# A change to a kernel

A Trainium2 kernel in Tile. Each change is traced through the code before it is run; then its result is given, and at the end why.

## The inputs

From the reference program:

~~~python
kernel_name = 'mk_seq_preln_d1_jaxref_r8_9670b2'
~~~

The reference program's inputs, by name, type and shape:

~~~text
L0_attn_x: float32 [16, 256, 128]
L0_attn_Wq: float32 [128, 128]
L0_attn_Wk: float32 [128, 128]
L0_attn_Wv: float32 [128, 128]
L0_attn_Wo: float32 [128, 128]
L0_ffn_Wqkv: float32 [6, 128, 3072]
L0_ffn_q_scale: float32 [6, 64]
L0_ffn_k_scale: float32 [6, 64]
L0_ffn_Wo: float32 [6, 1024, 128]
L0_ffn_ln_g: float32 [6, 128]
L0_ffn_ln_b: float32 [6, 128]
L0_ffn_W1: float32 [6, 128, 682]
L0_ffn_b1: float32 [6, 682]
L0_ffn_W2: float32 [6, 341, 128]
L0_ffn_b2: float32 [6, 128]
~~~

## The kernel

This version passes the check below.

~~~python
from contextlib import ExitStack
import concourse.bass as bass
import concourse.tile as tile
from concourse import mybir
from concourse._compat import with_exitstack
F32 = mybir.dt.float32
BF16 = mybir.dt.bfloat16
I32 = mybir.dt.int32
AF = mybir.ActivationFunctionType
ALU = mybir.AluOpType
AX = mybir.AxisListType
PSUM = bass.MemoryType.PSUM
NSEQ, S, E = 16, 256, 128
DEPTH = 6
HEADS = 16
DH = 64
INNER = HEADS * DH
NCH = INNER // 128
NG = HEADS // 4
WIN = 32
DI = 341
DI_PARTS = [(0, 128), (128, 128), (256, 85)]
NEG = -1.0e30
NEG2 = -(2.0**80)
C_ID, C_CEN, C_BLK, C_MEAN, C_POW = 0, 128, 256, 320, 321
C_CAUS, C_ONE, C_MASK = 325, 1349, 1350
C_ALL = 2374
V_G, V_B, V_B2, V_B1, V_QK = 0, 1, 2, 3, 9
V_ALL = 13
@with_exitstack
def tile_transformer(
    ctx: ExitStack,
    tc: tile.TileContext,
    x: bass.AP,
    wq: bass.AP,
    wk: bass.AP,
    wv: bass.AP,
    wo: bass.AP,
    f_wqkv: bass.AP,
    f_wo: bass.AP,
    f_w1: bass.AP,
    f_w2: bass.AP,
    f_vecs: bass.AP,
    consts: bass.AP,
    tables: bass.AP,
    out: bass.AP,
):
    nc = tc.nc
    P = 128
    const = ctx.enter_context(tc.tile_pool(name="const", bufs=1))
    cst = const.tile([P, C_CAUS], F32, name="cst")
    nc.sync.dma_start(cst, consts[:, 0:C_CAUS])
    ident = cst[:, C_ID : C_ID + 128]
    center = cst[:, C_CEN : C_CEN + 128]
    blk = [cst[:, C_BLK + 32 * k : C_BLK + 32 * k + 32] for k in range(2)]
    mean1 = cst[:, C_MEAN : C_MEAN + 1]
    mhalf = cst[:, C_POW : C_POW + 4]
    vecs = const.tile([P, DEPTH, V_ALL], F32, name="vecs")
    ident_b = const.tile([P, P], BF16, name="ident_b")
    nc.vector.tensor_copy(ident_b, ident)
    mask_b = const.tile([P, 2, 512], BF16, name="mask_b")
    qks = const.tile([P, DEPTH, 2, 2], F32, name="qks")
    yT = [const.tile([P, 2 * S], F32, name=f"yT_{b}") for b in range(NSEQ // 2)]
    def rsqrt(dst, src):
        n = dst.shape[-1]
        nc.gpsimd.tensor_tensor(dst, src, mhalf[:, :n], ALU.pow)
    last = {}
    engines = {e.engine for e in (nc.tensor, nc.vector, nc.scalar, nc.gpsimd)}
    def in_order(traced, pinned):
        for i in nc.cur_bb.bb.instructions[traced:]:
            if i.engine not in engines:
                continue
            if pinned and i.engine in last:
                tc.add_manual_dep(
                    i,
                    last[i.engine],
                    mybir.DependencyInfo(mybir.DependencyClass.NoSync, mybir.DependencyReason.DATA),
                    reason="in_order",
                )
            last[i.engine] = i.name
    with ExitStack() as st:
        wpool = st.enter_context(tc.tile_pool(name="w1", bufs=1))
        p4 = st.enter_context(tc.tile_pool(name="s1p4", bufs=4))
        p2 = st.enter_context(tc.tile_pool(name="s1p2", bufs=2))
        epool = st.enter_context(tc.tile_pool(name="w1e", bufs=1))
        e2 = st.enter_context(tc.tile_pool(name="s1e2", bufs=2))
        e3 = st.enter_context(tc.tile_pool(name="s1e3", bufs=3))
        ps_a = st.enter_context(tc.tile_pool(name="ps_a", bufs=6, space=PSUM))
        ps_b = st.enter_context(tc.tile_pool(name="ps_b", bufs=2, space=PSUM))
        def psum_b(name):
            return ps_b.tile([P, 512], F32, tag="b", name=name)
        x1 = [wpool.tile([P, 2, E], F32, name=f"x1_{s}") for s in range(NSEQ)]
        nc.sync.dma_start(x1[0], x[0].rearrange("(t p) e -> p t e", p=P))
        cst1 = epool.tile([P, C_ALL - C_CAUS], F32, name="cst1")
        nc.sync.dma_start(cst1, consts[:, C_CAUS:])
        one8 = cst1[:, C_ONE - C_CAUS : C_ONE - C_CAUS + 1]
        causal_b = epool.tile([P, 2, 4, P], BF16, name="causal_b")
        nc.vector.tensor_copy(causal_b, cst1[:, 0:1024].rearrange("p (a r n) -> p a r n", a=2, r=4))
        wq_sb = epool.tile([P, 512], F32, name="wq_sb")
        wk_sb = epool.tile([P, 512], F32, name="wk_sb")
        wv_sb = wpool.tile([P, E], F32, name="wv_sb")
        wo_sb = wpool.tile([P, E], F32, name="wo_sb")
        nc.scalar.dma_start(wq_sb, wq)
        nc.scalar.dma_start(wk_sb, wk)
        nc.scalar.dma_start(wv_sb, wv)
        nc.scalar.dma_start(wo_sb, wo)
        for s in range(1, NSEQ):
            nc.sync.dma_start(x1[s], x[s].rearrange("(t p) e -> p t e", p=P))
        nc.scalar.dma_start(vecs, f_vecs)
        for k in range(2):
            for half in range(2):
                for quarter in range(4):
                    r = 32 * quarter
                    col = V_QK + 2 * k + (half + quarter) % 2
                    nc.gpsimd.tensor_copy(qks[r : r + 32, :, k, half], vecs[r : r + 32, :, col])
        nc.gpsimd.tensor_copy(
            mask_b.rearrange("p a n -> p (a n)"), cst1[:, C_MASK - C_CAUS : C_MASK - C_CAUS + 1024]
        )
        vaug = [wpool.tile([P, 2, 16, 32], F32, name=f"vaug_{i}") for i in range(3)]
        for va in vaug:
            nc.gpsimd.memset(va, 0.0)
            nc.gpsimd.memset(va[:, :, :, 8:9], 1.0)
        tops = [epool.tile([P, 2, 4, 4, 32], F32, name=f"tops_{i}") for i in range(2)]
        for m in tops:
            nc.gpsimd.memset(m, 0.0)
        xns1, xnT1, q4s, k4s, q5s, exs1, o1s, ons, oTs, part = ({} for _ in range(10))
        def normed(s, tag):
            src = x1[s]
            stats = p4.tile([P, 2, 6], F32, tag="stats", name=f"st_{tag}{s}")
            mv = p4.tile([P, 2, 2], F32, tag="mv", name=f"mv_{tag}{s}")
            for t in range(2):
                nc.vector.bn_stats(stats[:, t, :], src[:, t, :])
                nc.vector.bn_aggr(mv[:, t, :], stats[:, t, :])
            var = p4.tile([P, 2], F32, tag="var", name=f"var_{tag}{s}")
            nc.vector.tensor_scalar(var, mv[:, :, 1], 1e-5, None, ALU.add)
            rstd = p4.tile([P, 2], F32, tag="rstd", name=f"rstd_{tag}{s}")
            rsqrt(rstd, var)
            xn = p2.tile([P, 2, E], F32, tag=f"xn{tag}", name=f"xn_{tag}{s}")
            for t in range(2):
                nc.gpsimd.tensor_scalar(
                    xn[:, t, :], src[:, t, :], mv[:, t, 0:1], rstd[:, t : t + 1], ALU.subtract, ALU.mult
                )
            xns1[s, tag] = xn
        def turned(s, tag):
            xn = xns1.pop((s, tag))
            if tag == "a":
                dst = xnT1[s] = p2.tile([P, S], F32, tag="xnT", name=f"xnT_{s}")
            else:
                dst = yT[s // 2][:, (s % 2) * S : (s % 2 + 1) * S]
            ps = psum_b(f"lnT_{tag}{s}")
            for t in range(2):
                nc.tensor.transpose(ps[:, t * P : (t + 1) * P], xn[:, t, :], ident)
            if tag == "a":
                nc.vector.tensor_copy(dst, ps[:, :S])
            else:
                nc.scalar.copy(dst, ps[:, :S])
        def project_qk(s, of_q):
            if of_q:
                dst = q4s[s] = e2.tile([P, 4, S], F32, tag="q4", name=f"q4_{s}")
            else:
                dst = k4s[s] = e3.tile([P, 4, S], F32, tag="k4", name=f"k4_{s}")
            w = wq_sb if of_q else wk_sb
            for gg in range(2):
                ps = psum_b(f"qk1_{s}").rearrange("p (g n) -> p g n", g=2)
                for g in range(2):
                    c = (2 * gg + g) * P
                    nc.tensor.matmul(ps[:, g, :], w[:, c : c + P], xnT1[s], start=True, stop=True)
                d = dst[:, 2 * gg : 2 * gg + 2]
                if of_q:
                    nc.scalar.copy(d, ps)
                else:
                    nc.vector.tensor_scalar(d, ps, one8, None, ALU.add)
        def project_v1(s):
            xnT = xnT1.pop(s)
            ps = psum_b(f"v1_{s}")
            for t in range(2):
                nc.tensor.matmul(ps[:, t * P : (t + 1) * P], xnT[:, t * P : (t + 1) * P], wv_sb, start=True, stop=True)
            nc.scalar.copy(
                vaug[s % 3][:, :, :, 0:8], ps[:, :S].rearrange("p (t h d) -> p t h d", t=2, d=8)
            )
        BLOCKS = ((0, 0), (1, 0), (1, 1))
        def round_of(name, down, across, a, b, masked):
            ps = [ps_a.tile([P, 512], F32, tag="a", name=f"{name}_{i}") for i in range(4)]
            if masked is not None:
                for r in range(4):
                    for i in range(4):
                        row = slice(32 * i, 32 * i + 32)
                        nc.tensor.matmul(
                            ps[i][32 * r : 32 * r + 32, :],
                            ident_b[row, row],
                            causal_b[row, masked, r].unsqueeze(1).to_broadcast([32, 4, P]),
                            start=True, stop=False, skip_group_check=True,
                        )
            for g in range(4):
                for i in range(4):
                    r = slice(32 * i, 32 * i + 32)
                    nc.tensor.matmul(
                        ps[i][:, g * P : (g + 1) * P],
                        a[r, g, down * P : (down + 1) * P],
                        b[r, g, across * P : (across + 1) * P],
                        start=masked is None,
                        stop=True,
                        skip_group_check=True,
                    )
            return ps
        def largest(s, rd):
            top = tops[s % 2]
            bq, bk = BLOCKS[rd]
            ps = round_of(f"sc1_{s}_{rd}", bq, bk, q4s[s], k4s[s], 0 if bq == bk else None)
            if rd:
                part[rd] = p2.tile([P, 4, 4], F32, tag=f"part{rd}", name=f"part_{s}_{rd}")
            for i in range(4):
                dst = part[rd][:, i, :] if rd else top[:, 0, :, i, 8]
                nc.vector.tensor_reduce(dst, ps[i].rearrange("p (g n) -> p g n", g=4), AX.X, ALU.max)
            if rd == 2:
                nc.vector.tensor_tensor(
                    top[:, 1, :, :, 8].rearrange("p g i -> p i g"), part[1], part[2], ALU.max
                )
        def lower(s):
            q4 = q4s.pop(s)
            q5 = q5s[s] = e2.tile([P, 4, S], F32, tag="q5", name=f"q5_{s}")
            for gg in range(2):
                ps = psum_b(f"mT_{s}_{gg}").rearrange("p (g n) -> p g n", g=2)
                for g in range(2):
                    for t in range(2):
                        nc.tensor.transpose(
                            ps[:, g, t * P : (t + 1) * P],
                            tops[s % 2][:, t, 2 * gg + g].rearrange("p i d -> p (i d)"),
                            ident,
                        )
                h = slice(2 * gg, 2 * gg + 2)
                nc.vector.tensor_tensor(q5[:, h], q4[:, h], ps, ALU.subtract)
        def weights(s, rd):
            bq, bk = BLOCKS[rd]
            ps = round_of(f"st1_{s}_{rd}", bk, bq, k4s[s], q5s[s], 1 if bq == bk else None)
            ex = exs1[s, rd] = p2.tile([P, 4, 4, P], F32, tag=f"ex1{rd}", name=f"ex1_{s}_{rd}")
            for i in range(4):
                nc.scalar.activation(
                    ex[:, i].rearrange("p g n -> p (g n)"), ps[i], AF.Exp, scale=float(8.0**-0.5)
                )
        def values(s, gg):
            va = vaug[s % 3]
            if gg == 0:
                o1s[s] = p2.tile([P, 4, S], F32, tag="o1", name=f"o1_{s}")
            ps = psum_b(f"po1_{s}_{gg}").rearrange("p (g n) -> p g n", g=2)
            for g in range(2):
                for rd, (bq, bk) in enumerate(BLOCKS):
                    for i in range(4):
                        nc.tensor.matmul(
                            ps[32 * i : 32 * i + 32, g, bq * P : (bq + 1) * P],
                            va[:, bk, 8 * gg + 4 * g + i, :],
                            exs1[s, rd][:, i, 2 * gg + g, :],
                            start=(bk == 0),
                            stop=(bk == bq),
                            skip_group_check=True,
                        )
            nc.scalar.copy(o1s[s][:, 2 * gg : 2 * gg + 2, :], ps)
        def divide(s):
            o_ = o1s.pop(s)
            on_ = ons[s] = p2.tile([P, 2, 16, 8], F32, tag="on", name=f"on_{s}")
            for t in range(2):
                ps = psum_b(f"ot1_{s}_{t}")
                for g in range(4):
                    nc.tensor.transpose(ps[:, g * P : (g + 1) * P], o_[:, g, t * P : (t + 1) * P], ident)
                ps = ps.rearrange("p (h d) -> p h d", d=32)
                rec = p4.tile([P, 16], F32, tag="rec1", name=f"rec1_{s}_{t}")
                nc.vector.reciprocal(rec, ps[:, :, 8])
                nc.vector.tensor_tensor(
                    on_[:, t], ps[:, :, 0:8], rec.unsqueeze(2).to_broadcast([P, 16, 8]), ALU.mult
                )
        def join(s):
            on_ = ons.pop(s)
            oT = oTs[s] = p2.tile([P, S], F32, tag="oT1", name=f"oT1_{s}")
            ps = psum_b(f"oT1_{s}")
            for t in range(2):
                nc.tensor.transpose(
                    ps[:, t * P : (t + 1) * P], on_[:, t].rearrange("p h d -> p (h d)"), ident
                )
            nc.scalar.copy(oT, ps[:, :S])
        def finish(s):
            oT = oTs.pop(s)
            ps = psum_b(f"pr1_{s}")
            for t in range(2):
                c = slice(t * P, (t + 1) * P)
                nc.tensor.matmul(ps[:, c], oT[:, c], wo_sb, start=True, stop=True)
            nc.vector.tensor_tensor(
                x1[s], ps[:, :S].rearrange("p (t e) -> p t e", t=2), x1[s], ALU.add
            )
            nc.sync.dma_start(out[s].rearrange("(t p) e -> p t e", p=P), x1[s])
        def on(s, f, *a):
            if 0 <= s < NSEQ:
                f(s, *a)
        for s in range(-3, NSEQ + 3):
            traced = len(nc.cur_bb.bb.instructions)
            on(s, largest, 0)
            on(s - 2, values, 0)
            on(s - 2, values, 1)
            on(s - 1, weights, 0)
            on(s - 2, divide)
            on(s + 2, turned, "a")
            on(s - 3, normed, "b")
            on(s, largest, 1)
            on(s + 1, project_qk, True)
            on(s - 1, weights, 1)
            on(s + 1, project_qk, False)
            on(s + 3, normed, "a")
            on(s, largest, 2)
            on(s + 1, project_v1)
            on(s - 2, join)
            on(s - 3, turned, "b")
            on(s - 1, weights, 2)
            on(s, lower)
            on(s - 2, finish)
            in_order(traced, True)
    with ExitStack() as st:
        p4 = st.enter_context(tc.tile_pool(name="p4", bufs=4))
        wpool = st.enter_context(tc.tile_pool(name="w2", bufs=1))
        p1 = st.enter_context(tc.tile_pool(name="p1", bufs=1))
        p2 = st.enter_context(tc.tile_pool(name="p2", bufs=2))
        p3 = st.enter_context(tc.tile_pool(name="p3", bufs=3))
        e2 = st.enter_context(tc.tile_pool(name="e2", bufs=2))
        e6 = st.enter_context(tc.tile_pool(name="e6", bufs=6))
        f5 = st.enter_context(tc.tile_pool(name="f5", bufs=5))
        f4 = st.enter_context(tc.tile_pool(name="f4", bufs=4))
        f2 = st.enter_context(tc.tile_pool(name="f2", bufs=2))
        fpool = st.enter_context(tc.tile_pool(name="f1", bufs=1))
        ps_o = st.enter_context(tc.tile_pool(name="ps_o", bufs=4, space=PSUM))
        ps_s = st.enter_context(tc.tile_pool(name="ps_s", bufs=2, space=PSUM))
        def psum2(name):
            return ps_s.tile([P, 2, 512], F32, tag="s", name=name)
        def psum1(name):
            return ps_o.tile([P, 512], F32, tag="o", name=name)
        vn = [wpool.tile([P, 2, NG, 2, DH], F32, name=f"vn_{u}") for u in range(2)]
        vs = [wpool.tile([P, 2, NG, 2, DH], F32, name=f"vs_{u}") for u in range(2)]
        def block(r, h):
            return 4 * (r // 2) + 2 * h + r % 2
        W = {}
        def load_qk(l, g):
            w = fpool.tile([P, 2, 2, P], F32, tag=f"wqk{g}", name=f"wqk_{l}_{g}")
            src = f_wqkv[l][:, : 2 * INNER].rearrange("p (k h t d) -> p k t h d", k=2, t=2, d=32)
            for k in range(2):
                for t in range(2):
                    nc.sync.dma_start(
                        w[:, k, t, :].rearrange("p (i d) -> p i d", d=32), src[:, k, t, 4 * g : 4 * g + 4, :]
                    )
            W["qk", g] = w
        def load_tables(l):
            ab = f2.tile([P, 2, 2, 2, S], F32, tag="ab", name=f"ab_{l}")
            nc.sync.dma_start(ab.rearrange("p k f t n -> p (k f t) n"), tables)
            for k in range(2):
                nc.gpsimd.tensor_tensor(
                    ab[:, k],
                    ab[:, k],
                    qks[:, l, k, :].unsqueeze(1).unsqueeze(3).to_broadcast([P, 2, 2, S]),
                    ALU.mult,
                )
            W["ab", l] = ab
        def load_v(l):
            W["v"] = wpool.tile([P, 2, NG, 2, DH], F32, tag="wv", name=f"wv_{l}")
            src = f_wqkv[l][:, 2 * INNER :].rearrange("p (g u y) -> p u g y", g=NG, u=2)
            for u in range(2):
                nc.sync.dma_start(W["v"][:, u].rearrange("p g x d -> p g (x d)"), src[:, u])
        def load_out(l):
            w = wpool.tile([P, 2, 4, E], F32, tag="wout", name=f"wout_{l}")
            for x in range(2):
                for g in range(2):
                    nc.sync.dma_start(
                        w[64 * x : 64 * x + 64, g],
                        f_wo[l].rearrange("(g x i d) e -> g x d i e", g=2, x=2, i=4, d=DH)[g, x],
                    )
            W["out"] = w
        def load_glu(l):
            w1 = wpool.tile([P, 2 * DI], F32, tag="w1", name=f"w1_{l}")
            nc.sync.dma_start(w1, f_w1[l])
            w2 = wpool.tile([P, 3, E], F32, tag="w2", name=f"w2_{l}")
            for i, (a, n) in enumerate(DI_PARTS):
                nc.sync.dma_start(w2[:n, i, :], f_w2[l][a : a + n, :])
            W["1"], W["2"] = w1, w2
        xs, sq2s, t12s, sq, tq, us, rn, kbs, ao, sims, exs, aTs, pos, xns, hs = ({} for _ in range(15))
        def shifted(dst, s):
            y = yT[s // 2][:, (s % 2) * S : (s % 2 + 1) * S]
            nc.gpsimd.tensor_copy(dst[0:64, :], y[0:64, :])
            nc.gpsimd.memset(dst[64:128, 0:1], 0.0)
            nc.gpsimd.tensor_copy(dst[64:128, 1:S], y[64:128, 0 : S - 1])
        def shift(n):
            xs[n] = f4.tile([P, S], F32, tag="xs", name=f"xs_{n}")
            shifted(xs[n], n % NSEQ)
        def proj_qk(n, g, k):
            l, s = divmod(n, NSEQ)
            if s == 0 and k == 0:
                load_qk(l, g)
                if g == 0:
                    load_tables(l)
            if k == 0:
                sq2s[n, g] = e2.tile([P, 2, 2, S], F32, tag="sq2", name=f"sq2_{n}_{g}")
                t12s[n, g] = e2.tile([P, 2, 2, 2, S], F32, tag="t12", name=f"t12_{n}_{g}")
            sq2, t12 = sq2s[n, g], t12s[n, g]
            ps = psum1(f"qk_{n}_{g}_{k}")
            for t in range(2):
                nc.tensor.matmul(ps[:, t * S : t * S + S], W["qk", g][:, k, t, :], xs[n], start=True, stop=True)
            nc.scalar.activation(sq2[:, k].rearrange("p t n -> p (t n)"), ps, AF.Square)
            nc.vector.tensor_tensor(
                t12[:, k].rearrange("p f t n -> p f (t n)"),
                ps.unsqueeze(1).to_broadcast([P, 2, 2 * S]),
                W["ab", l][:, k].rearrange("p f t n -> p f (t n)"),
                ALU.mult,
            )
            if k == 1:
                sq[n, g] = f5.tile([P, 2, S], F32, tag="sq", name=f"sq_{n}_{g}")
                tq[n, g] = e6.tile([P, 2, 2, S], F32, tag="tq", name=f"tq_{n}_{g}")
                nc.gpsimd.tensor_tensor(sq[n, g], sq2[:, :, 0, :], sq2[:, :, 1, :], ALU.add)
                for t in range(2):
                    nc.gpsimd.tensor_tensor(tq[n, g][:, t], t12[:, :, 0, t, :], t12[:, :, 1, 1 - t, :], ALU.add)
        def norms(n):
            ps = psum1(f"n_{n}")
            for k in range(2):
                for g in range(NG):
                    nc.tensor.matmul(
                        ps[32 * g : 32 * g + 32, :S], blk[k], sq[n, g][:, k], start=(k == 0), stop=(k == 1)
                    )
            n2 = p2.tile([P, 2, 2, 64], F32, tag="n2", name=f"n2_{n}")
            nc.scalar.copy(n2, ps[:, :S].rearrange("p (a h m) -> p h a m", a=2, h=2))
            return n2
        def roots(n, n2):
            ps = psum1(f"nT_{n}").rearrange("p (h g m) -> p h g m", h=4, g=4)
            for h in range(2):
                nc.tensor.transpose(
                    ps[:, h].rearrange("p g m -> p (g m)"), n2[:, h].rearrange("p a m -> p (a m)"), ident
                )
            x = p2.tile([P, 2, NG, 8], F32, tag="nx", name=f"nx_{n}")
            nc.vector.tensor_scalar(x, ps[:, 0:2, :, 0:8], 1e-24, None, ALU.max)
            y = p3.tile([P, 2, NG, 8], F32, tag="rn", name=f"rn_{n}")
            x_, y_ = (v.rearrange("p h g m -> p (h g m)") for v in (x, y))
            nc.vector.tensor_scalar(y_.bitcast(I32), x_.bitcast(I32), -0.5, 1597463007.0, ALU.mult, ALU.add)
            for _ in range(3):
                z = p4.tile([P, 64], F32, tag="nz", name=f"nz_{n}")
                nc.vector.tensor_tensor(z, x_, y_, ALU.mult)
                nc.vector.scalar_tensor_tensor(z, z, -0.5, y_, ALU.mult, ALU.mult)
                nc.vector.scalar_tensor_tensor(y_, z, 1.5, y_, ALU.add, ALU.mult)
            rn[n] = y
            kb = p1.tile([P, 2, NG, P], F32, tag="kb", name=f"kb_{n}")
            nc.gpsimd.tensor_copy(
                kb.rearrange("p h g (i d) -> p (h g) i d", d=32),
                y.rearrange("p h g m -> p (h g) m")[:, :, 4:8].unsqueeze(3).to_broadcast([P, 8, 4, 32]),
            )
            kbs[n] = kb
        def spread_k(n, j):
            ps = bcs[n, j] = psum1(f"bc_{n}_{j}").rearrange("p (g n) -> p g n", g=2)
            for g in range(2):
                for h in range(2):
                    nc.tensor.transpose(
                        ps[:, g].rearrange("p (a h m) -> p h a m", a=2, h=2)[:, h], kbs[n][:, h, 2 * j + g, :], ident
                    )
        def norm_k(n, j):
            if j == 0:
                for u in range(2):
                    us[n, u] = p3.tile([P, NG, 2, S], F32, tag="us", name=f"us_{n}_{u}")
            ps = bcs.pop((n, j))
            for a in range(2):
                g = 2 * j + a
                t4 = tq.pop((n, g))
                k = t4[:, :, 1]
                nc.vector.tensor_tensor(k, k, ps[:, a].unsqueeze(1).to_broadcast([P, 2, S]), ALU.mult)
                for u in range(2):
                    nc.sync.dma_start(us[n, u][:, g], t4[64 * u : 64 * u + 64])
        def proj_v(n, u, c):
            l, s = divmod(n, NSEQ)
            if u == 0 and c == 0 and s == 0:
                load_v(l)
            ps = psum1(f"v_{n}_{u}_{c}")
            nc.tensor.matmul(
                ps, xs[n][:, P * c : P * c + P], W["v"][:, u].rearrange("p g x d -> p (g x d)"), start=True, stop=True
            )
            v, w = vn[u], vs[u]
            if n == 0 and c == 0:
                nc.gpsimd.memset(w[0:WIN, 0], 0.0)
            nc.scalar.copy(v[:, c].rearrange("p g x d -> p (g x d)"), ps)
            nc.sync.dma_start(w[WIN:P, c], v[0 : P - WIN, c])
            if c == 0:
                nc.sync.dma_start(w[0:WIN, 1], v[P - WIN : P, 0])
        def masks(n, u):
            ps = sims[n, u] = psum2(f"sim_{n}_{u}")
            for r in range(4):
                for x in range(2):
                    w = 2 * x + r % 2
                    row = slice(32 * w, 32 * w + 32)
                    nc.tensor.matmul(
                        ps[WIN * r : WIN * r + WIN, x, :],
                        ident_b[row, row],
                        mask_b[row, 0 if r == 0 else 1, :],
                        start=True,
                        stop=False,
                        skip_group_check=True,
                    )
        def sim(n, u, g):
            ps, qk = sims[n, u], us[n, u]
            for h in range(2):
                for r in range(4):
                    c = block(r, h)
                    first = WIN if c == 0 else 0
                    col = 128 * g + 64 * h
                    for x in range(2):
                        part = slice(64 * x, 64 * x + 64)
                        nc.tensor.matmul(
                            ps[WIN * r : WIN * r + WIN, x, col + first : col + 64],
                            qk[part, g, 0, WIN * c : WIN * c + WIN],
                            qk[part, g, 1, WIN * (c - 1) + first : WIN * (c + 1)],
                            start=False,
                            stop=True,
                            skip_group_check=True,
                        )
        def soften(n, i):
            ps = sims[n, i // 2][:, i % 2]
            sm = p3.tile([P, NG, 2, 64], F32, tag="sm", name=f"sm_{n}_{i}")
            nc.vector.tensor_tensor(
                sm,
                ps.rearrange("p (g h k) -> p g h k", g=NG, h=2),
                rn[n].rearrange("p h g m -> p g h m")[:, :, :, i].unsqueeze(3).to_broadcast([P, NG, 2, 64]),
                ALU.mult,
            )
            seg = sm.rearrange("p g h k -> p (g h) k")
            mx = p4.tile([P, 8], F32, tag="mx", name=f"mx_{n}_{i}")
            nc.vector.tensor_reduce(mx, seg, AX.X, ALU.max)
            nc.gpsimd.tensor_tensor(seg, seg, mx.unsqueeze(2).to_broadcast([P, 8, 64]), ALU.subtract)
            sms[n, i] = sm
        def power(n, i):
            sm = sms.pop((n, i))
            ex = p4.tile([P, NG, P], F32, tag="ex", name=f"ex_{n}_{i}")
            nc.scalar.activation(ex.rearrange("p g k -> p (g k)"), sm.rearrange("p g h k -> p (g h k)"), AF.Exp)
            exs[n, i] = ex
        def share(n, i):
            seg = exs[n, i].rearrange("p g (h k) -> p (g h) k", h=2)
            rec = p4.tile([P, 8], F32, tag="rec", name=f"rec_{n}_{i}")
            nc.vector.tensor_reduce(rec, seg, AX.X, ALU.add)
            nc.vector.reciprocal(rec, rec)
            on = nc.vector if i == 1 else nc.gpsimd
            on.tensor_tensor(seg, seg, rec.unsqueeze(2).to_broadcast([P, 8, 64]), ALU.mult)
        def attn_T(n, i):
            ex = exs.pop((n, i))
            ps = psum1(f"aT_{n}_{i}").rearrange("p (g n) -> p g n", g=NG)
            for g in range(NG):
                nc.tensor.transpose(ps[:, g, :], ex[:, g], ident)
            aT = p3.tile([P, NG, P], F32, tag="aT", name=f"aT_{n}_{i}")
            nc.scalar.copy(aT, ps)
            aTs[n, i] = aT
        def attn_v(n, i):
            aT = aTs.pop((n, i))
            u, x = divmod(i, 2)
            if x == 0:
                pos[n, u] = psum2(f"po_{n}_{u}").rearrange("p h (x g m) -> p h x g m", x=2, g=2)
                ao[n, u] = p1.tile([P, 2, 2, 2, P], F32, tag=f"ao{u}", name=f"ao_{n}_{u}")
            po = pos[n, u]
            for g in range(2):
                for r in range(4):
                    v = (vs, vn)[r % 2][u]
                    for y in range(2):
                        for h in range(2):
                            nc.tensor.matmul(
                                po[DH * y : DH * y + DH, h, x, g, WIN * r : WIN * r + WIN],
                                v[64 * h : 64 * h + 64, r // 2, 2 * g + y, x, :],
                                aT[64 * h : 64 * h + 64, 2 * g + y, WIN * r : WIN * r + WIN],
                                start=True,
                                stop=True,
                                skip_group_check=True,
                            )
            nc.scalar.copy(ao[n, u][:, x], po[:, :, x])
        def project_out(n, u):
            l, s = divmod(n, NSEQ)
            if s == 0 and u == 0:
                load_out(l)
            a = ao.pop((n, u))
            ps = psum1(f"wo_{n}_{u}")
            for j in range(4):
                g, x = divmod(j, 2)
                nc.tensor.matmul(
                    ps[:, :S].rearrange("p (h m) -> p h m", h=2), W["out"][:, g, 2 * u + x, :], a[:, x, :, g, :],
                    start=(j == 0), stop=(j == 3)
                )
            y = yT[s // 2][:, (s % 2) * S : (s % 2 + 1) * S].rearrange("p (a h m) -> p h a m", a=2, h=2)
            nc.vector.tensor_tensor(y, ps[:, :S].rearrange("p (h a m) -> p h a m", h=2, a=2), y, ALU.add)
        x2s, bcs, sms = {}, {}, {}
        def glu_shift(m):
            b = m % 8
            x2 = x2s[m] = p1.tile([P, 2 * S], F32, tag="gl", name=f"x2_{m}")
            for i in range(2):
                shifted(x2[:, i * S : (i + 1) * S], 2 * b + i)
        def glu_center(m):
            x2 = x2s.pop(m)
            ps = psum1(f"cen_{m}")
            nc.tensor.matmul(ps, center, x2, start=True, stop=True)
            sq2 = p1.tile([P, 2 * S], F32, tag="h1", name=f"fsq_{m}")
            nc.scalar.activation(sq2, ps, AF.Square)
            xc = p1.tile([P, 2 * S], F32, tag="h2", name=f"xc_{m}")
            nc.scalar.copy(xc, ps)
            xns[m] = sq2, xc
        def glu_var(m):
            sq2, xc = xns[m]
            pv = psum1(f"pv_{m}")
            for t in range(4):
                nc.tensor.matmul(pv[:, t : t + 1], sq2[:, t * P : (t + 1) * P], mean1, start=True, stop=True)
            var = p4.tile([P, 4], F32, tag="var", name=f"var_{m}")
            nc.vector.tensor_scalar(var, pv[:, :4], 1e-5, None, ALU.add)
            rstd = p4.tile([P, 4], F32, tag="rstd", name=f"rstd_{m}")
            rsqrt(rstd, var)
            xns[m] = rstd, xc
        def glu_norm(m):
            l = m // 8
            rstd, xc = xns[m]
            ps = psum1(f"rs_{m}")
            for t in range(4):
                nc.tensor.matmul(
                    ps[:, t * P : (t + 1) * P],
                    rstd[:, t : t + 1].to_broadcast([P, P]),
                    ident,
                    start=True,
                    stop=True,
                    is_transpose=True,
                )
            xn = p1.tile([P, 2 * S], F32, tag="xn", name=f"xn_{m}")
            nc.vector.tensor_tensor(xn, ps, xc, ALU.mult)
            nc.gpsimd.tensor_scalar(xn, xn, vecs[:, l, V_G : V_G + 1], vecs[:, l, V_B : V_B + 1], ALU.mult, ALU.add)
            xns[m] = xn
        def glu_part(mm, i):
            l = mm // 8
            if mm % 8 == 0 and i == 0:
                load_glu(l)
            xn = xns[mm]
            a, m = DI_PARTS[i]
            pg, ph = psum1(f"hg_{mm}_{i}"), psum1(f"ha_{mm}_{i}")
            nc.tensor.matmul(pg[:m], W["1"][:, DI + a : DI + a + m], xn, start=True, stop=True)
            nc.tensor.matmul(ph[:m], W["1"][:, a : a + m], xn, start=True, stop=True)
            g = p1.tile([P, 2 * S], F32, tag="gl", name=f"g_{mm}_{i}")
            nc.scalar.activation(g[:m], pg[:m], AF.Gelu, bias=vecs[:m, l, V_B1 + 3 + i : V_B1 + 4 + i])
            h = p1.tile([P, 2 * S], F32, tag=f"h{i}", name=f"h_{mm}_{i}")
            nc.vector.scalar_tensor_tensor(
                h[:m], ph[:m], vecs[:m, l, V_B1 + i : V_B1 + i + 1], g[:m], ALU.add, ALU.mult
            )
            hs[mm, i] = h
        def glu_out(mm):
            l, b = divmod(mm, 8)
            ps = psum1(f"w2_{mm}")
            for i, (a, m) in enumerate(DI_PARTS):
                nc.tensor.matmul(ps, W["2"][:m, i, :], hs[mm, i][:m], start=(i == 0), stop=(i == 2))
            nc.vector.scalar_tensor_tensor(yT[b], ps, vecs[:, l, V_B2 : V_B2 + 1], yT[b], ALU.add, ALU.add)
        def leave(s):
            ps = psum1(f"fin_{s}")
            for t in range(2):
                c0 = (s % 2) * S + t * P
                nc.tensor.transpose(ps[:, t * P : (t + 1) * P], yT[s // 2][:, c0 : c0 + P], ident)
            res = p2.tile([P, 2, E], F32, tag="res", name=f"res_{s}")
            nc.sync.dma_start(res, out[s].rearrange("(t p) e -> p t e", p=P))
            nc.vector.tensor_tensor(res, ps[:, :S].rearrange("p (t e) -> p t e", t=2), res, ALU.add)
            nc.sync.dma_start(out[s].rearrange("(t p) e -> p t e", p=P), res)
        N = DEPTH * NSEQ
        def has(n):
            return 0 <= n < N
        def do(n, f, *a):
            if has(n):
                f(n, *a)
        n2s = {}
        def sums(n):
            n2s[n] = norms(n)
        def half(n, u):
            even = n % 2 == 0
            m = n // 2 - 1 if even else (n - 3) // 2
            glu = lambda m: 0 <= m < N // 2
            i, j = 2 * u, 2 * u + 1
            b, bu = (n, 0) if u else (n - 1, 1)
            bi, bj = 2 * bu, 2 * bu + 1
            do(b, share, bi)
            do(b, share, bj)
            do(n, sim, u, 0)
            do(n, sim, u, 1)
            for k in range(2):
                do(n + 2, proj_qk, i, k)
            if u == 0:
                do(n + 1, sums)
            else:
                do(n + 1, spread_k, 1)
                do(n + 1, norm_k, 1)
                if not even and glu(m):
                    glu_norm(m)
            do(n, sim, u, 2)
            do(n, sim, u, 3)
            do(n, soften, i)
            do(n, soften, j)
            do(n - 1, project_out, u)
            if u:
                do(n + 3, shift)
                if even and glu(m):
                    glu_shift(m)
            elif has(n + 1):
                roots(n + 1, n2s.pop(n + 1))
            do(b, attn_T, bi)
            do(b, attn_T, bj)
            do(n + 2, proj_qk, j, 0)
            do(b, attn_v, bi)
            if not even and u == 0 and glu(m):
                glu_center(m)
            if even and u == 0 and glu(m - 1):
                glu_part(m - 1, 2)
            if not even and glu(m):
                if u == 0:
                    glu_var(m)
                else:
                    glu_part(m, 0)
                    glu_part(m, 1)
            do(n + 2, proj_qk, j, 1)
            if u == 0:
                do(n + 1, spread_k, 0)
                do(n + 1, norm_k, 0)
            do(n, power, i)
            do(n, power, j)
            do(b, attn_v, bj)
            do(*((n, masks, 1) if u == 0 else (n + 1, masks, 0)))
            if even and u and glu(m - 1):
                glu_out(m - 1)
                if m - 1 >= (DEPTH - 1) * 8:
                    leave(2 * ((m - 1) % 8))
                    leave(2 * ((m - 1) % 8) + 1)
            do(n, proj_v, u, 0)
            do(n, proj_v, u, 1)
        do(0, shift)
        last.clear()
        for n in range(-2, N + 3):
            for u in range(2):
                traced = len(nc.cur_bb.bb.instructions)
                half(n, u)
                in_order(traced, 0 <= n < N)
def _constants():
    import numpy as np
    c = np.zeros((128, C_ALL), np.float32)
    c[:, C_ID : C_ID + 128] = np.eye(128, dtype=np.float32)
    c[:, C_CEN : C_CEN + 128] = np.eye(128, dtype=np.float32) - np.float32(1 / 128)
    tri = np.where(np.arange(128)[None, :] > np.arange(128)[:, None], NEG, 0.0)
    tri = np.stack([tri, tri.T]).reshape(2, 4, 32, 128).transpose(2, 0, 1, 3).reshape(32, 1024)
    c[:, C_CAUS : C_CAUS + 1024] = np.tile(tri, (4, 1))
    q, k = np.arange(WIN)[:, None], np.arange(2 * WIN)[None, :]
    m = np.where((q + WIN - k >= 0) & (q + WIN - k <= WIN), 0.0, NEG2).astype(np.float32)
    mask = np.zeros((4, WIN, 2, 4, 2, 2 * WIN), np.float32)
    mask[:] = m[None, :, None, None, None, :]
    mask[:, :, 0, :, 0, :WIN] = NEG2
    c[:, C_MASK : C_MASK + 1024] = mask.reshape(128, 1024)
    for i in range(4):
        for part in range(2):
            c[32 * i : 32 * i + 32, C_BLK + 32 * part + 4 * part + i] = 1.0
    c[:, C_MEAN] = 1 / 128
    for i in range(4):
        c[32 * i + 8, C_ONE] = 1.0
    c[:, C_POW : C_POW + 4] = -0.5
    half = np.arange(0, DH, 2, dtype=np.float32)
    inv_freq = np.float32(1.0) / np.float32(10000.0) ** (half / np.float32(DH))
    t = np.arange(S, dtype=np.float32)
    freqs = t[:, None] * inv_freq[None, :]
    base = (half + np.float32(0.4 * DH)) / np.float32(1.4 * DH)
    power = (t - S // 2) / np.float32(16)
    scale = base[None, :] ** power[:, None]
    i = np.arange(128) % 32
    cos, sin, sc = np.cos(freqs).T[i], np.sin(freqs).T[i], scale.T[i]
    qc, qs, kc, ks = 8 * cos * sc, 8 * sin * sc, cos / sc, sin / sc
    tables = np.stack([qc, qc, qs, -qs, kc, kc, ks, -ks], 1).astype(np.float32)
    return c, np.ascontiguousarray(tables)
def kernel(**inputs):
    import numpy as np
    import concourse.bacc as bacc
    from concourse.bass_utils import run_bass_kernel_spmd
    a = {k: np.asarray(v) for k, v in inputs.items()}
    def heads_apart(w):
        p = np.zeros((E, 16, 32), w.dtype)
        p[:, :, :8] = w.T.reshape(E, 16, 8)
        return p.reshape(E, 512)
    vecs = np.zeros((128, DEPTH, V_ALL), np.float32)
    vecs[:, :, V_G] = a["L0_ffn_ln_g"].T
    vecs[:, :, V_B] = a["L0_ffn_ln_b"].T
    vecs[:, :, V_B2] = a["L0_ffn_b2"].T
    b1 = a["L0_ffn_b1"]
    for part in range(2):
        for i, (o, n) in enumerate(DI_PARTS):
            vecs[:n, :, V_B1 + 3 * part + i] = b1[:, part * DI + o : part * DI + o + n].T
    feat = np.arange(128) % 64
    turned = (feat + 32) % 64
    for i, (name, idx) in enumerate((("q", feat), ("q", turned), ("k", feat), ("k", turned))):
        vecs[:, :, V_QK + i] = a[f"L0_ffn_{name}_scale"][:, idx].T
    consts, tables = _constants()
    arrays = {
        "x": a["L0_attn_x"],
        "wq": heads_apart(a["L0_attn_Wq"]),
        "wk": heads_apart(a["L0_attn_Wk"]),
        "wv": a["L0_attn_Wv"].T,
        "wo": a["L0_attn_Wo"].T,
        "f_wqkv": a["L0_ffn_Wqkv"],
        "f_wo": a["L0_ffn_Wo"],
        "f_w1": a["L0_ffn_W1"],
        "f_w2": a["L0_ffn_W2"],
        "f_vecs": vecs,
        "consts": consts,
        "tables": tables,
    }
    nc = bacc.Bacc("TRN2", target_bir_lowering=False, num_devices=1)
    in_map, args = {}, []
    for name, v in arrays.items():
        v = np.ascontiguousarray(v)
        in_map[f"in_{name}_dram"] = v
        args.append(nc.dram_tensor(f"in_{name}_dram", v.shape, F32, kind="ExternalInput").ap())
    args.append(nc.dram_tensor("out_0_dram", (NSEQ, S, E), F32, kind="ExternalOutput").ap())
    with tile.TileContext(nc) as tc:
        tile_transformer(tc, *args)
    r = run_bass_kernel_spmd(nc, [in_map], core_ids=[0])
    return r.results[0]["out_0_dram"]
~~~

## The check

Each version is built for the chip and then run in the instruction-level simulator with its race detector on. The run must end, and the outputs must be finite and agree with the reference within bounds. A version can fail by a data race, a semaphore race, a deadlock, NaN or inf, wrong values, a read of memory that it has not written, or a refusal by the build. The simulator fills memory that was never written with NaN and refuses most reads of bytes that still belong to an earlier tile. Tile gives a tile its slot at its first write; tiles of one tag take their slots in the order in which the code first writes them, while other ready work may be reordered; a deadlock over slots is found when the kernel is built. The race detector takes semaphore waits and drains, with what follows from them, as order. Queue order serves between TensorE's matmuls and transposes, except in the row-tile case below; on another engine it does not order a compute instruction's write after an earlier compute instruction's read, whatever the distance. It also counts as data races, when nothing orders them, two engines on one PSUM bank and 32-partition quadrant, reads included; two matmuls from different row tiles of one tiling mode into one bank and quadrant; and two Pool instructions in which different Q7 cores both read or both write the same 16 partitions, the cores being counted from each operand's start partition. A wait on an engine's compute instruction covers its earlier compute instructions. Most reads of SBUF or PSUM bytes last written under another tensor's name are refused, padding included.

## Change 1, to the kernel above

~~~diff
--- before.py
+++ after.py
@@ -22,9 +22,9 @@
 DI_PARTS = [(0, 128), (128, 128), (256, 85)]
 NEG = -1.0e30
 NEG2 = -(2.0**80)
-C_ID, C_CEN, C_BLK, C_MEAN, C_POW = 0, 128, 256, 320, 321
-C_CAUS, C_ONE, C_MASK = 325, 1349, 1350
-C_ALL = 2374
+C_ID, C_CEN, C_BLK, C_MEAN, C_POW = 0, 128, 256, 320, 352
+C_CAUS, C_ONE, C_MASK = 356, 1380, 1381
+C_ALL = 2405
 V_G, V_B, V_B2, V_B1, V_QK = 0, 1, 2, 3, 9
 V_ALL = 13
 @with_exitstack
@@ -53,7 +53,7 @@
     ident = cst[:, C_ID : C_ID + 128]
     center = cst[:, C_CEN : C_CEN + 128]
     blk = [cst[:, C_BLK + 32 * k : C_BLK + 32 * k + 32] for k in range(2)]
-    mean1 = cst[:, C_MEAN : C_MEAN + 1]
+    mean32 = cst[:, C_MEAN : C_MEAN + 32]
     mhalf = cst[:, C_POW : C_POW + 4]
     vecs = const.tile([P, DEPTH, V_ALL], F32, name="vecs")
     ident_b = const.tile([P, P], BF16, name="ident_b")
@@ -597,9 +597,18 @@
             sq2, xc = xns[m]
             pv = psum1(f"pv_{m}")
             for t in range(4):
-                nc.tensor.matmul(pv[:, t : t + 1], sq2[:, t * P : (t + 1) * P], mean1, start=True, stop=True)
+                nc.tensor.matmul(
+                    pv[32 * t : 32 * t + 32, :P], mean32, sq2[:, t * P : (t + 1) * P], start=True, stop=True
+                )
+            rows = p4.tile([P, P], F32, tag="vr", name=f"vr_{m}")
+            nc.scalar.copy(rows, pv[:, :P])
+            xns[m] = rows, xc
+        def glu_turn(m):
+            rows, xc = xns[m]
+            pv = psum1(f"vT_{m}")
+            nc.tensor.transpose(pv[:, :P], rows, ident)
             var = p4.tile([P, 4], F32, tag="var", name=f"var_{m}")
-            nc.vector.tensor_scalar(var, pv[:, :4], 1e-5, None, ALU.add)
+            nc.vector.tensor_scalar(var, pv[:, :P].rearrange("p (t k) -> p t k", k=32)[:, :, 0], 1e-5, None, ALU.add)
             rstd = p4.tile([P, 4], F32, tag="rstd", name=f"rstd_{m}")
             rsqrt(rstd, var)
             xns[m] = rstd, xc
@@ -693,10 +702,11 @@
                 roots(n + 1, n2s.pop(n + 1))
             do(b, attn_T, bi)
             do(b, attn_T, bj)
-            do(n + 2, proj_qk, j, 0)
+            do(n, proj_v, u, 0)
             do(b, attn_v, bi)
             if not even and u == 0 and glu(m):
                 glu_center(m)
+            do(n + 2, proj_qk, j, 0)
             if even and u == 0 and glu(m - 1):
                 glu_part(m - 1, 2)
             if not even and glu(m):
@@ -706,6 +716,8 @@
                     glu_part(m, 0)
                     glu_part(m, 1)
             do(n + 2, proj_qk, j, 1)
+            if not even and u == 0 and glu(m):
+                glu_turn(m)
             if u == 0:
                 do(n + 1, spread_k, 0)
                 do(n + 1, norm_k, 0)
@@ -718,7 +730,6 @@
                 if m - 1 >= (DEPTH - 1) * 8:
                     leave(2 * ((m - 1) % 8))
                     leave(2 * ((m - 1) % 8) + 1)
-            do(n, proj_v, u, 0)
             do(n, proj_v, u, 1)
         do(0, shift)
         last.clear()
@@ -744,7 +755,7 @@
     for i in range(4):
         for part in range(2):
             c[32 * i : 32 * i + 32, C_BLK + 32 * part + 4 * part + i] = 1.0
-    c[:, C_MEAN] = 1 / 128
+    c[:, C_MEAN : C_MEAN + 32] = 1 / 128
     for i in range(4):
         c[32 * i + 8, C_ONE] = 1.0
     c[:, C_POW : C_POW + 4] = -0.5
~~~

### Trace

1. The hunks in diff order.
   - Column constants: `C_MEAN` stays at 320, `C_POW` goes to 352, `C_CAUS` to 356, `C_ONE` to 1380, `C_MASK` to 1381 and `C_ALL` to 2405. Tile `cst` widens.
   - `mean1` (one column) becomes `mean32` (32 columns).
   - `glu_var` does four matmuls into 32-partition bands of an "o" PSUM tile, with a ScalarE copy to new tile `rows`, pool `p4`, tag "vr".
   - New `glu_turn` transposes `rows` into another "o" tile, then computes `var` and `rstd`.
   - In `half`, `proj_v(n, u, 0)` moves ahead of `attn_v(b, bi)`, and `proj_qk(n+2, j, 0)` moves behind `glu_center`.
   - `glu_turn(m)` is called after `proj_qk(n+2, j, 1)`.
   - The old `proj_v(n, u, 0)` call goes.
   - `_constants` fills 32 mean columns.

2. Constant layout. Identity is 0..127, center 128..255, blk 256..319, mean 320..351, pow 352..355, causal 356..1379, one 1380 and mask 1381..2404. These abut without overlap. `cst1` holds 2405 - 356 = 2049 columns, the same as 2374 - 325 = 2049. The slices of `cst1` use `C_ONE - C_CAUS` = 1024 and `C_MASK - C_CAUS` = 1025, both unchanged. The host array is sized from `C_ALL`, and the DMA of `consts[:, 0:C_CAUS]` writes all of `mean32`. This part holds.

3. Variance values. `matmul(pv[32*t:32*t+32, :P], mean32, sq2[:, t*P:(t+1)*P])` has stationary [128, 32] and moving [128, 128], so each output is [32, 128]. Every row in band t is the feature mean for token block t. For t = 0, 1 and 3 the bands start at 0, 32 and 96, which are legal column tiles. All use K = 128 and therefore the same row tile. The four bands are different quadrants, so each `start=True` clears only its own bits. The copy reads all 128 partitions and 128 columns, all written.

4. Transpose. After `transpose(pv[:, :P], rows, ident)`, column 32*t + k of partition p is the mean for token p of block t. The view `"p (t k) -> p t k", k=32` at k = 0 gives columns 0, 32, 64 and 96, shape [P, 4], matching `var`. VectorE may read fp32 PSUM. `glu_norm` later expects `(rstd, xc)` with `rstd` of shape [P, 4], and that is what `glu_turn` leaves. Values agree.

5. Does the moved `proj_v` overwrite V that attention still needs? At n = 5, u = 0, it writes `vn[0]` and `vs[0]`, while the following `attn_v(4, 2)` reads index 1. The readers of index 0 for sequence 4 were traced in `half(4, 1)`. At u = 1 it writes index 1, while `attn_v(5, 0)` reads index 0. The index 1 readers for sequence 4 were in `half(5, 0)`. At n = 0 the `memset(w[0:WIN, 0], 0.0)` still precedes all readers. At n = 95, `half(96, 0)` still reads index 1, and `do` blocks any further `proj_v`. Chunk 0 of its own sequence still comes before use.

6. Could the weight or input be missing for it? At n = 16, `load_v(1)` follows `proj_v(15, 1, 1)`, the last reader of the old tile. `xs[n]` is made in `half(n-3, 1)`, and `xs[0]` by `do(0, shift)`. Its slot is first reused by `shift(n+4)` in `half(n+1, 1)`, after both chunks. Closed.

7. PSUM slots. Every "o" tile among `proj_v`, `proj_qk`, `glu_center`, `glu_var` and `glu_turn` is filled and evacuated by instructions traced before the next such tile is first written. No pinned engine order has to pass a later instruction to free a slot. `rows`, `var` and `rstd` have four slots each, with one `m` in flight. No slot cycle appears.

8. SBUF space in the second part. The new tag costs 4 x 512 = 2048 bytes per partition, so the total is worth forming. Tiles are padded to 32 bytes.
   - `const`: cst 356 x 4 = 1424, padded 1440; vecs 320; ident_b 256; mask_b 2048; qks 96; yT 8 x 2048 = 16384. Sum 20544.
   - `p4`: (nz 256 + mx 32 + ex 2048 + rec 32 + var 32 + rstd 32 + vr 512) x 4 = 2944 x 4 = 11776.
   - `w2` pool: vn 8192, vs 8192, wv 4096, wout 4096, w1 2728 padded 2752, w2 1536. Sum 28864.
   - `p1`: kb 4096, ao0 and ao1 8192, gl, h0, h1, h2 and xn 5 x 2048 = 10240. Sum 22528.
   - `p2`: (n2 1024 + nx 256 + res 1024) x 2 = 4608.
   - `p3`: (rn 256 + us 8192 + sm 2048 + aT 2048) x 3 = 37632.
   - `e2`: (sq2 4096 + t12 8192) x 2 = 24576.
   - `e6`: tq 4096 x 6 = 24576.
   - `f5`: sq 2048 x 5 = 10240.
   - `f4`: xs 1024 x 4 = 4096.
   - `f2`: ab 8192 x 2 = 16384.
   - `f1`: wqk 2048 x 4 tags = 8192.

9. Running total: 20544, 32320, 61184, 83712, 88320, 125952, 150528, 175104, 185344, 189440, 205824, 214016 bytes.

10. Limit. The Trainium skill's page on SBUF gives 224 KiB active per partition less 16 KiB of DMA-descriptor scratch, about 208 KiB, which is 212992 bytes. The sum is 214016, over by 1024. Does the method agree with the passing version? There cst is 1300 padded to 1312 (128 less) and vr is absent (2048 less), giving 211840, which fits with 1152 to spare. The growth of 2176 exceeds that margin. Dropping all padding would save under 200 bytes, so rounding does not rescue it. The first part's pools are closed by their `ExitStack` before these open and cannot add to or relieve this sum.

11. Weighing. The arithmetic, band layout, V ordering and slot order all hold. The only fault found is space: the second part asks for 209 KiB against 208 KiB. It is met at the build, before any schedule matters. The remaining doubt is whether the usable size is exactly 208 KiB. The forecast is a refusal by the build for lack of SBUF.

Verdict before the run: the build refuses it (chance of passing: 6 in 100).

### Result

The version was refused by the build.

~~~text
ValueError: Not enough space for pool "f1" with 8 kb per partition, max_allocated=0 in MemoryType.SB. There was 6.84375 kb per partition left
  Pool allocated at kernel.py:326
  line 818, in kernel: tile_transformer(tc, *args)
~~~

## Trying a fix

Steps 8 to 11 found this. Pool "f1" needs 8 kb, 8192 bytes; the message leaves 6.84375 kb, 7008 bytes, so 1184 are missing. Tag "vr" in `p4` takes 2048. A repair must free 1184: `p2` would free 1024, `p1` frees 1536.

~~~diff
--- before.py
+++ after.py
@@ -601,5 +601,5 @@
                     pv[32 * t : 32 * t + 32, :P], mean32, sq2[:, t * P : (t + 1) * P], start=True, stop=True
                 )
-            rows = p4.tile([P, P], F32, tag="vr", name=f"vr_{m}")
+            rows = p1.tile([P, P], F32, tag="vr", name=f"vr_{m}")
             nc.scalar.copy(rows, pv[:, :P])
             xns[m] = rows, xc
~~~

With one slot for "vr", 7008 + 1536 = 8544 bytes are left for "f1", which takes 8192, so 352 remain. The single slot is written in `glu_var(m)` and last read by the transpose in `glu_turn(m)` of the same `half`; the next write comes two sequences later, so no slot cycle arises. The remaining risk is a schedule or value fault hidden by the build refusal, which the traced V order and PSUM bands make unlikely. Chance of passing: 90 in 100.

The patched version passed the check.

The run confirms that the second part now fits and that one "vr" slot passes the schedule and value checks; the patched version was not run on a chip. The patch cures the fault and keeps the whole change. It gives up three spare slots: the next `rows` copy waits for the previous transpose. Sharing the "xn" tag of `p1` is another place by the code, untested.

## Why change 1 failed

A pool must fit in what the pools still open leave free, and a tag costs its padded size times `bufs`. The first half of the rule comes from the message, the second from the count in step 8. Pools are placed in the order in which the code opens them, so the first one that no longer fits meets the shortage, here the last one, though it did not grow. Before the change, 992 bytes of slack protected it.

On a chip. The build refuses this version, so no program exists and nothing reaches a chip.

The trace in hindsight. The forecast of a refusal was right, for the right cause; steps 8 to 10 decided it by forming the whole sum.

The tile sizes recount correctly. Step 10 is false in two figures derived from its limit of 212992: "over by 1024" should be 1184, and "1152 to spare" should be 992. The room left by the message puts the usable space for these pools at 212832, 160 less than step 10 took.

The result settles step 11's doubt about the exact size: the limit is tighter, so the overflow is larger. The findings of steps 3 to 7 are compatible with the pass of the patched version, where the same lines stand except that `rows` has one slot and not the four of step 7. The refused version itself was not run.

When a change adds a tile under a new tag to a pool in a kernel near the SBUF limit, multiply its padded size by the tag's `bufs` (under an existing tag, only the growth of the tag's largest tile counts), add the growth of any widened tile times its own `bufs`, and compare with the room left by a full sum of the open pools.
